# Shorter tail for the last unit: split second-norm statistics, fused scale and residual on the Vector engine, early residual load, output stored in two halves

A Trainium2 kernel in raw Bass, reviewed for correctness before it was run.

## The reference

~~~python
import numpy as np
import jax
import jax.numpy as jnp
def _softmax(x, axis=-1):
    return jax.nn.softmax(x, axis=axis)
def _gelu(x):
    return jax.nn.gelu(x, approximate=True)
def _silu(x):
    return jax.nn.silu(x)
def _sigmoid(x):
    return jax.nn.sigmoid(x)
def _layernorm(x, axis=-1, eps=1e-05):
    m = jnp.mean(x, axis=axis, keepdims=True)
    v = jnp.var(x, axis=axis, keepdims=True)
    return (x - m) / jnp.sqrt(v + eps)
def _scatter_add(tgt, idx, src, axis=0):
    return tgt.at[idx].add(src)
def _segment_sum(src, seg, n):
    return jax.ops.segment_sum(src, seg, n)
kernel_name = 'mk_adj_preln_d2_adj_r2_726514'
def setup_inputs(seed: int=0):
    np.random.seed(seed)
    _w = jnp.asarray
    def _rec_inputs():
        import jax
        import jax.numpy as jnp
        _gk = jax.random.key(seed)
        x = 7.22e-05 + 1 * jax.random.normal(jax.random.fold_in(_gk, 1), (128, 128, 256), jnp.float32)
        _w = (1.0 + jnp.arange(128, dtype=jnp.float32)) ** (-0.5)
        _w = _w / _w.mean()
        _pij = jnp.clip(0.03125 * _w[:, None] * _w[None, :], 0.0, 1.0)
        _a = jax.random.uniform(jax.random.fold_in(_gk, 2), (128, 128, 128)) < _pij
        adj = _a.astype(jnp.int32)
        return (x, adj)
    x, adj = _rec_inputs()
    def _L0_gnn_setup():
        import jax, jax.numpy as jnp
        import numpy as np
        ALPHA = 0.2
        NEG_INF = -1000000000.0
        key = jax.random.key(seed)
        k1, k2, k3, k4 = jax.random.split(key, 4)
        B, N, IN, OUT = (8, 1024, 256, 32)
        graph_input = jax.random.normal(k1, (B, N, IN), dtype=jnp.float32)
        adj = jax.random.randint(k2, (B, N, N), 0, 2, dtype=jnp.int32)
        W_fc = jax.random.normal(k3, (OUT, IN), dtype=jnp.float32) * (1.0 / np.sqrt(IN))
        W_attn = jax.random.normal(k4, (1, 2 * OUT), dtype=jnp.float32) * (1.0 / np.sqrt(2 * OUT))
        return {'graph_input': graph_input, 'adj': adj, 'W_fc': W_fc, 'W_attn': W_attn}
    _L0_gnn_all = _L0_gnn_setup()
    _L0_gnn_in = {k: v for k, v in _L0_gnn_all.items() if k in ('W_fc', 'W_attn')}
    del _L0_gnn_all
    def _L1_gnn_setup():
        import jax, jax.numpy as jnp
        import numpy as np
        L = 3
        D = 256
        B, N = (8, 512)
        EPS = 1e-05
        def layernorm(x, gamma, beta):
            mu = jnp.mean(x, axis=-1, keepdims=True)
            var = jnp.var(x, axis=-1, keepdims=True)
            return (x - mu) * jax.lax.rsqrt(var + EPS) * gamma + beta
        key = jax.random.key(seed)
        ks = jax.random.split(key, 12)
        s = 1.0 / np.sqrt(D)
        node_features = jax.random.normal(ks[0], (B, N, D), dtype=jnp.float32)
        adjacency_matrix = jax.random.randint(ks[1], (B, N, N), 0, 2, dtype=jnp.int32)
        return {'node_features': node_features, 'adjacency_matrix': adjacency_matrix, 'attn_w': jax.random.normal(ks[2], (L, 2 * D), dtype=jnp.float32) * (1.0 / np.sqrt(2 * D)), 'attn_b': jax.random.normal(ks[3], (L,), dtype=jnp.float32) * 0.01, 'W1': jax.random.normal(ks[4], (L, D, 4 * D), dtype=jnp.float32) * s, 'b1': jnp.zeros((L, 4 * D), dtype=jnp.float32), 'W2': jax.random.normal(ks[5], (L, 4 * D, D), dtype=jnp.float32) * (1.0 / np.sqrt(4 * D)), 'b2': jnp.zeros((L, D), dtype=jnp.float32), 'g1': jnp.ones((L, D), dtype=jnp.float32), 'beta1': jnp.zeros((L, D), dtype=jnp.float32), 'g2': jnp.ones((L, D), dtype=jnp.float32), 'beta2': jnp.zeros((L, D), dtype=jnp.float32)}
    _L1_gnn_all = _L1_gnn_setup()
    _L1_gnn_in = {k: v for k, v in _L1_gnn_all.items() if k in ('attn_w', 'attn_b', 'W1', 'b1', 'W2', 'b2', 'g1', 'beta1', 'g2', 'beta2')}
    del _L1_gnn_all
    return {'x': x, 'adj': adj, 'L0_gnn_W_fc': _L0_gnn_in['W_fc'], 'L0_gnn_W_attn': _L0_gnn_in['W_attn'], 'L1_gnn_attn_w': _L1_gnn_in['attn_w'], 'L1_gnn_attn_b': _L1_gnn_in['attn_b'], 'L1_gnn_W1': _L1_gnn_in['W1'], 'L1_gnn_b1': _L1_gnn_in['b1'], 'L1_gnn_W2': _L1_gnn_in['W2'], 'L1_gnn_b2': _L1_gnn_in['b2'], 'L1_gnn_g1': _L1_gnn_in['g1'], 'L1_gnn_beta1': _L1_gnn_in['beta1'], 'L1_gnn_g2': _L1_gnn_in['g2'], 'L1_gnn_beta2': _L1_gnn_in['beta2']}
def reference(x, adj, L0_gnn_W_fc, L0_gnn_W_attn, L1_gnn_attn_w, L1_gnn_attn_b, L1_gnn_W1, L1_gnn_b1, L1_gnn_W2, L1_gnn_b2, L1_gnn_g1, L1_gnn_beta1, L1_gnn_g2, L1_gnn_beta2):
    import jax
    import jax.numpy as jnp
    def _L0_gnn_ref(graph_input, adj, W_fc, W_attn):
        import jax, jax.numpy as jnp
        import numpy as np
        ALPHA = 0.2
        NEG_INF = -1000000000.0
        h = jnp.einsum('bni,oi->bno', graph_input, W_fc)
        out_dim = W_fc.shape[0]
        a1 = W_attn[0, :out_dim]
        a2 = W_attn[0, out_dim:]
        f1 = jnp.einsum('bno,o->bn', h, a1)
        f2 = jnp.einsum('bno,o->bn', h, a2)
        scores = jax.nn.leaky_relu(f1[:, :, None] + f2[:, None, :], negative_slope=ALPHA)
        scores = jnp.where(adj == 0, NEG_INF, scores)
        attn = jax.nn.softmax(scores, axis=2)
        h_prime = jnp.einsum('bnm,bmi->bni', attn, graph_input)
        return jax.nn.elu(h_prime)
    def _L1_gnn_ref(node_features, adjacency_matrix, attn_w, attn_b, W1, b1, W2, b2, g1, beta1, g2, beta2):
        import jax, jax.numpy as jnp
        import numpy as np
        L = 3
        D = 256
        B, N = (8, 512)
        EPS = 1e-05
        def layernorm(x, gamma, beta):
            mu = jnp.mean(x, axis=-1, keepdims=True)
            var = jnp.var(x, axis=-1, keepdims=True)
            return (x - mu) * jax.lax.rsqrt(var + EPS) * gamma + beta
        n = adjacency_matrix.shape[-1]
        mask = adjacency_matrix.astype(jnp.float32) + jnp.eye(n, dtype=jnp.float32) > 0
        x = node_features
        d = x.shape[-1]
        for l in range(attn_w.shape[0]):
            si = x @ attn_w[l, :d]
            sj = x @ attn_w[l, d:]
            scores = si[:, :, None] + sj[:, None, :] + attn_b[l]
            scores = jnp.where(scores >= 0, scores, 0.2 * scores)
            scores = jnp.where(mask, scores, -jnp.inf)
            attn = jax.nn.softmax(scores, axis=-1)
            agg = jnp.einsum('bij,bjd->bid', attn, x)
            h = layernorm(x + agg, g1[l], beta1[l])
            ff = jax.nn.gelu(h @ W1[l] + b1[l], approximate=False) @ W2[l] + b2[l]
            x = layernorm(h + ff, g2[l], beta2[l])
        return x
    h = jnp.maximum(_layernorm(x, axis=-1), 0.0)
    x = x + _L0_gnn_ref(h, adj, L0_gnn_W_fc, L0_gnn_W_attn)
    h = jnp.maximum(_layernorm(x, axis=-1), 0.0)
    x = x + _L1_gnn_ref(h, adj, L1_gnn_attn_w, L1_gnn_attn_b, L1_gnn_W1, L1_gnn_b1, L1_gnn_W2, L1_gnn_b2, L1_gnn_g1, L1_gnn_beta1, L1_gnn_g2, L1_gnn_beta2)
    return x
_drawn_inputs = setup_inputs
def setup_inputs(seed=0):
    import zlib
    import numpy as np
    out = dict(_drawn_inputs(seed))
    spreads = {'L1_gnn_b1': (0.0, 0.1),
     'L1_gnn_b2': (0.0, 0.1),
     'L1_gnn_g1': (1.0, 0.2),
     'L1_gnn_beta1': (0.0, 0.1),
     'L1_gnn_g2': (1.0, 0.2),
     'L1_gnn_beta2': (0.0, 0.1)}
    factors = {'L1_gnn_attn_b': 64.0}
    for name, (base, spread) in spreads.items():
        noise = np.random.default_rng([zlib.crc32(name.encode()), seed]).standard_normal(out[name].shape)
        drawn = base * np.exp(spread * noise) if base else spread * noise
        out[name] = jnp.asarray(drawn.astype(out[name].dtype))
    for name, factor in factors.items():
        out[name] = (out[name] * factor).astype(out[name].dtype)
    return out
~~~

## The kernel before

This version passed the check below.

Parts that the change does not touch are left out, as marked.

~~~python
from contextlib import ExitStack
import concourse.bass as bass
from concourse import mybir
ALU = mybir.AluOpType
ACT = mybir.ActivationFunctionType
AX = mybir.AxisListType.X
F32 = mybir.dt.float32
F32R = mybir.dt.float32r
BF16 = mybir.dt.bfloat16
I32 = mybir.dt.int32
P = 128
T = 4
EPS = 1e-5
SLOPE = 0.2
BIG = 2.0 ** 100
class Step:
    def __init__(self, s, off=0, off0=0):
        self.s, self.off, self.off0 = s, off, off0
    def nth(self, unit, per=1, j=None):
        return unit * per + (per if j is None else j) + self.off * per
    def nth0(self, group, per=1, j=None):
        return group * per + (per if j is None else j) + self.off0 * per
def build(nc, x, adj, w_fc, w_attn0, attn_w, attn_b, w1, b1, w2, b2, g1, beta1, g2, beta2, out):
    B, N, D = x.shape
    L = w1.shape[0]
    F = w1.shape[2]
    O = w_fc.shape[0]
    K1 = D // P
    C = F // P
    G = B // T
    CH = 8
    PER = L * CH
    FILL = 6
    U = L * G
    assert N == P and K1 == 2 and C == 8 and L == 3 and G % CH == 0
    def layer(n):
        return n % PER // CH
    def group(n):
# ... lines 39 to 42 left out
    xs_u = nc.dram_tensor("x_scratch", (L * G, P, T, D), F32, kind="Internal").ap()
    r_u = nc.dram_tensor("r_scratch", (G, P, T, D), F32, kind="Internal").ap()
    m_u = nc.dram_tensor("m_scratch", (G, P, T, P // 2), I32, kind="Internal").ap()
    ctx = ExitStack()
    with ctx:
        def sb(name, shape, dt=F32):
            return ctx.enter_context(nc.sbuf_tensor(name, shape, dt))
        def sem(name):
            return ctx.enter_context(nc.semaphore(name))
# ... lines 52 to 74 left out
        HC = C // 2
        with ExitStack() as stage:
            raw1 = [[stage.enter_context(nc.sbuf_tensor(f"raw1_{l}{k}", [P, F], F32)) for k in range(K1)]
                    for l in range(L)]
            raw2 = [[stage.enter_context(nc.sbuf_tensor(f"raw2_{l}{k}", [P, HC, D], F32)) for k in range(K1)]
# ... lines 80 to 130 left out
        bank = [ctx.enter_context(nc.psum_tensor(f"bank{i}", [P, 512], F32)) for i in range(4)]
# ... lines 132 to 134 left out
        ps_s = ctx.enter_context(nc.psum_tensor("ps_s", [P, T * P], F32))
        ps_s0 = ctx.enter_context(nc.psum_tensor("ps_s0", [P, T * P], F32))
        ps_u = [ctx.enter_context(nc.psum_tensor(f"ps_u{i}", [P, 512], F32)) for i in range(2)]
# ... lines 138 to 183 left out
        zt_ps = sem("zt_ps")
        zt_hi_ready = sem("zt_hi_ready")
        zt_lo_ready = sem("zt_lo_ready")
        ff1_done = sem("ff1_done")
        g_hi_ready = sem("g_hi_ready")
        gelu_done = sem("gelu_done")
        g_lo_ready = sem("g_lo_ready")
        ff2_done = sem("ff2_done")
        v_done = sem("v_done")
        st2_ready = sem("st2_ready")
        mv2_ready = sem("mv2_ready")
        ve2_ready = sem("ve2_ready")
        rs2_ready = sem("rs2_ready")
        nm2_ready = sem("nm2_ready")
        z2_ready = sem("z2_ready")
        xo_scaled = sem("xo_scaled")
        xo_shifted = sem("xo_shifted")
        xo_ready = sem("xo_ready")
        masks0_ready = sem("masks0_ready")
        dots0_ready = sem("dots0_ready")
        scores0_ready = sem("scores0_ready")
        max0_steps = sem("max0_steps")
        cc0_ready = sem("cc0_ready")
        e12_0_ready = sem("e12_0_ready")
        e0_ready = sem("e0_ready")
        rinv0_ready = sem("rinv0_ready")
        et0_ps = sem("et0_ps")
        et0_ready = sem("et0_ready")
        agg0_done = sem("agg0_done")
        elu_parts = sem("elu_parts")
        elu_sum = sem("elu_sum")
        x1_ready = sem("x1_ready")
        st3_ready = sem("st3_ready")
        mv3_ready = sem("mv3_ready")
        ve3_ready = sem("ve3_ready")
        rs3_ready = sem("rs3_ready")
        nm3_ready = sem("nm3_ready")
# ... lines 221 to 225 left out
        nm4_ready = sem("nm4_ready")
        h0_ready = sem("h0_ready")
        def live(u):
            return 0 <= u < U
# ... lines 230 to 261 left out
        def steps(eng, body, between):
# ... lines 263 to 271 left out
            for s in range(U - PER, U + 2):
                body(Step(s))
        def by_graph(eng, dst, src, other, op):
            for t in range(T):
                ins = eng.tensor_tensor(dst[:, t, :], src[:, t, :], other(t), op)
            return ins
        def affine(eng, st, u):
            l = layer(u)
            last = l == L - 1
            eng.wait_ge(z2_ready, st.nth(u))
            by_graph(eng, xo, xo, lambda t: g2_row[:, l, :], ALU.mult).then_inc(xo_scaled, 1)
            eng.wait_ge(xo_scaled, st.nth(u))
            by_graph(eng, xo, xo, lambda t: beta2_row[:, l, :], ALU.add).then_inc(xo_shifted if last else xo_ready, 1)
        def residual(eng, st, u):
            if layer(u) == L - 1:
                eng.wait_ge(xo_shifted, st.nth0(group(u)))
                eng.wait_ge(r_in, 16 * st.nth0(group(u)))
                by_graph(eng, xo, xo, lambda t: xin[1][:, t, :], ALU.add).then_inc(xo_ready, 1)
        block = ctx.enter_context(nc.Block())
        @block.sync
        def _(sp):
            def spread(v):
                return v.partition_broadcast(P)
            sp.dma_start(xin[0][:, :, :], x_u[0]).then_inc(xin_in, 16)
            sp.dma_start(x_rows(1)[:, :, :], x_u[1]).then_inc(x_odd_in, 16)
            sp.dma_start(wfc, w_fc).then_inc(attn_in, 16)
# ... lines 298 to 314 left out
            def other_weights():
                raw_weights(2)
                sp.dma_start(xo[:, 0:L, :], spread(b2)).then_inc(rows_in, 16)
                sp.dma_start(bb_row[:, :, :], spread(beta1)).then_inc(rows_in, 16)
                sp.dma_start(g1_row[:, :, :], spread(g1)).then_inc(rows_in, 16)
                sp.dma_start(g2_row[:, :, :], spread(g2)).then_inc(rows_in, 16)
                sp.dma_start(beta2_row[:, :, :], spread(beta2)).then_inc(rows_in, 16)
            def body(st):
                s = st.s
                v0, v1, v2, v3 = early(s), middle(s), late(s), end(s)
                if v3 is not None and v3 < CH:
                    sp.wait_ge(x1_ready, st.nth0(v3))
                    sp.dma_start(pick(r_u, st, v3), elu_r[:, :, :]).then_inc(r_out, 16)
                if v0 and not ahead(v0) and v0 not in (1, 2):
                    sp.wait_ge(h0_ready, st.nth0(v0 - 2 if v0 in (3, 4) else v0 - 1))
                    sp.dma_start(x_rows(v0)[:, :, :], pick(x_u, st, v0)).then_inc(
                        x_odd_in if v0 == 3 else xin_in, 32 if v0 == 4 else 16)
                if v0 == 1:
                    sp.wait_ge(h0_ready, st.nth0(0))
                    sp.dma_start(x_rows(2)[:, :, :], pick(x_u, st, 2)).then_inc(xin_in, 32)
                if v2 is not None and v2 < CH:
                    if v2:
                        sp.wait_ge(x1_ready, st.nth0(v2 - 1))
                    sp.dma_start(xin[1][:, :, :], pick(x_u, st, v2)).then_inc(xr_in, 16)
                if v0 is not None and s < 0:
                    if v0:
                        sp.wait_ge(masks0_ready, st.nth0(v0 - 1))
                        sp.wait_ge(masks_sum, st.nth0(v0 - 1))
                    sp.dma_start(adj_i[:, :, :], pick(adj_u, st, v0)).then_inc(adj_in, 16)
                if live(s + 3):
                    if live(s + 1):
                        sp.wait_ge(scores_ready, st.nth(s + 1))
                    first = layer(s + 3) == 0 and group(s + 3) < CH and s < PER
                    if first:
                        if live(s + 2):
                            sp.wait_ge(m_in, 16 * st.nth(s + 2))
                        sp.wait_ge(m_out, 16 * st.nth0(group(s + 3)))
                    sp.dma_start(m1[(s + 3) % 2][:, :, :].bitcast(I32), pick(m_u, st, group(s + 3))).then_inc(m_in, 16)
                    if layer(s + 3) == 0 and group(s + 3) == G - 1:
                        sp.wait_ge(h_out, 16 * st.nth0(group(s + 3) - CH))
                    if not first:
                        sp.wait_ge(u_done, st.nth(s + 1))
                        sp.dma_start(xb[(s + 3) % 2][:, :, :],
                                     pick(xs_u, st, layer(s + 3) * G + group(s + 3))).then_inc(x_in, 16)
                if live(s - 2):
                    if s >= PER and live(s + 4) and layer(s + 4) == 0 and group(s + 4) % CH == CH - 1:
                        sp.wait_ge(h_out, 16 * st.nth0(group(s + 4) - CH))
                    sp.wait_ge(xo_ready, st.nth(s - 2))
                    l, g = layer(s - 2), group(s - 2)
                    dst = pick(out_u, st, g) if l == L - 1 else pick(xs_u, st, (l + 1) * G + g)
                    sp.dma_start(dst, xo[:, :, :]).then_inc(y_out, 16)
                if live(s - 1) and layer(s - 1) == L - 1:
                    sp.dma_start(xin[1][:, :, :], pick(r_u, st, group(s - 1))).then_inc(r_in, 16)
                if v0 is not None and s >= 0:
                    if v0:
                        sp.wait_ge(masks0_ready, st.nth0(v0 - 1))
                        sp.wait_ge(masks_sum, st.nth0(v0 - 1))
                    sp.dma_start(adj_i[:, :, :], pick(adj_u, st, v0)).then_inc(adj_in, 16)
                if v3 is not None and v3 >= CH:
                    sp.wait_ge(r_out, 16 * st.nth0(v3))
                    sp.wait_ge(m_out, 16 * st.nth0(v3))
                    sp.wait_ge(x_made, st.nth0(v3))
                    sp.dma_start(pick(xs_u, st, v3), made(v3)[:, :, :]).then_inc(h_out, 16)
                if v1 is not None:
                    sp.wait_ge(masks_ready, st.nth0(v1))
                    sp.dma_start(pick(m_u, st, v1), m_new[:, :, :].bitcast(I32)).then_inc(m_out, 16)
                if v2 is not None and v2 >= CH:
                    sp.wait_ge(x1_ready, st.nth0(v2))
                    sp.dma_start(pick(r_u, st, v2), elu_r[:, :, :]).then_inc(r_out, 16)
                v = early(s + 1)
                if v is not None and ahead(v):
                    sp.dma_start(xin[0][:, :, :], pick(x_u, st, v)).then_inc(xin_in, 16)
            steps(sp, body, {-4: first_weights, -3: lambda: raw_weights(1), -2: other_weights})
            sp.wait_ge(y_out, 16 * U)
            sp.wait_ge(r_out, 16 * G)
            sp.wait_ge(h_out, 16 * (G - CH))
            sp.wait_ge(m_out, 16 * G)
        @block.tensor
        def _(pe):
            pe.wait_ge(attn_in, 16 * 2)
            for j in range(2):
                mm = pe.matmul(ps_s[:, j * D:(j + 1) * D], a_col[:, j:j + 1].to_broadcast((O, P)), wfc,
                               start=True, stop=True)
            mm.then_inc(v_ps, 1)
            def bias_shifts(l):
                pe.wait_ge(const_in, 16 * 3)
                pe.wait_ge(w_in[l], 16 * 2 * K1)
                for c in range(C):
                    for k in range(K1):
                        mm = pe.matmul(bank[3][:, l * C + c:l * C + c + 1], raw1[l][k][:, c * P:(c + 1) * P],
                                       beta1_col[:, l, k:k + 1], start=(k == 0), stop=(k == K1 - 1))
                mm.then_inc(b1_ps, 1)
            pe.wait_ge(ident_ready, 2)
            def score_rows(scores, mask, dot, done):
# ... lines 409 to 411 left out
                pe.matmul(scores[:, :], ident_b[:, :], mask.rearrange("p t m -> p (t m)"),
                          start=False, stop=True, skip_group_check=True).then_inc(done, 1)
            def turn_weights(dst, e, done):
                for t in range(T):
                    mm = pe.transpose(dst[:, t * P:(t + 1) * P], e[:, t, :], ident[:, :])
# ... lines 417 to 421 left out
            def body(st):
# ... lines 423 to 425 left out
                def hidden(c):
# ... lines 427 to 436 left out
                    if bank[turn[c]] in ps_y and c < 4 and live(s - 1):
                        pe.wait_ge(v_done, st.nth(s - 1, 2, turn[c] - 1))
                    if c >= 4:
                        low_done(pe, st, s, turn[:4].index(turn[c]))
# ... lines 441 to 540 left out
        def _(act):
# ... lines 542 to 548 left out
            def exps(e, scores, cols):
# ... lines 550 to 553 left out
                return a
            def normed(dst, src, rs, nm, function):
                for t in range(T):
                    a = act.activation(dst[:, t, :], src[:, t, :], function, bias=nm[:, t:t + 1], scale=rs[:, t:t + 1])
                return a
            def body(st):
# ... lines 560 to 567 left out
                def high_rows():
                    if live(s + 1):
                        act.wait_ge(zt_ps, st.nth(s + 1))
                        for k in range(K1):
                            src = fill_z[k] if s < 0 else ps_u[k]
                            act.activation(zt_hi[:, k, :], src[:, :], ACT.Copy).then_inc(zt_hi_ready, 1)
                def next_exps():
                    if live(s + 2):
                        act.wait_ge(cc_ready, st.nth(s + 2))
                        exps(e1, ps_s, cc).then_inc(e12_ready, 1)
                def first_exps():
                    if v1 is not None:
                        act.wait_ge(cc0_ready, st.nth0(v1))
                        if v1:
                            act.wait_ge(et0_ps, st.nth0(v1 - 1))
                        exps(e0, ps_s0, cc0).then_inc(e12_0_ready, 1)
                def first_rows():
                    if v0 is not None:
                        act.wait_ge(nm4_ready, st.nth0(v0))
                        if v0 >= 2:
                            act.wait_ge(agg0_done, st.nth0(v0 - 2, T))
                        if v0 >= CH + 2:
                            act.wait_ge(h_out, 16 * st.nth0(v0 - 2 - CH))
                        normed(h0[v0 % 2], x_rows(v0), rs4, nm4, ACT.Relu).then_inc(h0_ready, 1)
                def second_norm():
                    if live(s - 1):
                        act.wait_ge(nm2_ready, st.nth(s - 1))
                        if live(s - 2):
                            act.wait_ge(y_out, 16 * st.nth(s - 2))
                        normed(xo, vb, rs2, nm2, ACT.Identity).then_inc(z2_ready, 1)
                def first_norm():
                    if early_norm(s):
                        act.wait_ge(nm1_ready, st.nth(s + 1))
                        normed(ub, ub, rs1, nm1, ACT.Identity).then_inc(z_ready, 1)
                def make_rows():
                    if v3 is not None:
                        act.wait_ge(nm3_ready, st.nth0(v3))
                        if v3 < CH and live(s + 1):
                            act.wait_ge(u_done, st.nth(s + 1))
                        normed(made(v3), elu_r, rs3, nm3, ACT.Relu).then_inc(x_made, 1)
                def elus():
                    if v2 is not None:
                        act.wait_ge(rinv0_ready, st.nth0(v2))
                        if v2:
# ... lines 612 to 672 left out
        def _(dve):
            done = [0]
            def link(ins):
                done[0] += 1
                ins.then_inc(pro, 1)
                dve.wait_ge(pro, done[0])
            link(dve.memset(neg_half[:, :], -0.5))
            dve.wait_ge(v_ps, 1)
            link(dve.tensor_copy(v_row.rearrange("p a d -> p (a d)"), ps_s[:, :]))
            def low_halves(l):
                for k in range(K1):
                    dve.wait_ge(w_hi_ready, 2 * (K1 * l + k) + 1)
                    dve.scalar_tensor_tensor(out=w1_lo[:, l, k, :], in0=raw1[l][k][:, :],
                                             scalar=g1_col[:, l, k:k + 1], in1=w1_hi[:, l, k, :].bitcast(F32),
                                             op0=ALU.mult, op1=ALU.subtract).then_inc(w1_ready, 1)
            def rows():
                dve.wait_ge(b1_ps, L)
                dve.tensor_tensor(b1_eff.rearrange("p l c -> p (l c)"), bank[3][:, 0:L * C],
                                  b1_col.rearrange("p l c -> p (l c)"), ALU.add).then_inc(b1_ready, 1)
                dve.wait_ge(rows_in, 16 * 5)
                link(dve.tensor_tensor(bb_row[:, :, :], bb_row[:, :, :], xo[:, 0:L, :], ALU.add))
                link(dve.tensor_scalar(beta2_row[:, L - 1, :], beta2_row[:, L - 1, :], -1.0, None, ALU.add))
            def branch_biases(nth, u, scores, sm, dot, cols, per_head, steps_sem, ready):
# ... lines 696 to 698 left out
                else:
                    dve.tensor_scalar(sm[:, 1, :], dot[:, 0, :], per_head, None, ALU.add).then_inc(steps_sem, 1)
                dve.wait_ge(steps_sem, nth(u, 3, 1))
                dve.tensor_tensor(sm[:, 2, :], sm[:, 0, :], sm[:, 1, :], ALU.add).then_inc(steps_sem, 1)
                dve.wait_ge(steps_sem, nth(u, 3, 2))
                dve.scalar_tensor_tensor(out=sm[:, 3, :], in0=sm[:, 2, :], scalar=SLOPE, in1=sm[:, 2, :],
                                         op0=ALU.mult, op1=ALU.max).then_inc(steps_sem, 1)
                dve.wait_ge(steps_sem, nth(u, 3, 3))
                dve.tensor_tensor(cols[:, 0, :], sm[:, 1, :], sm[:, 3, :], ALU.subtract)
                dve.scalar_tensor_tensor(out=cols[:, 1, :], in0=sm[:, 1, :], scalar=SLOPE, in1=sm[:, 3, :],
                                         op0=ALU.mult, op1=ALU.subtract).then_inc(ready, 1)
            def weights(nth, u, e, scores, rs, ri, e12, e_done, r_done):
                dve.wait_ge(e12, nth(u))
                for t in range(T):
                    ins = dve.scalar_tensor_tensor(out=e[:, t, :], in0=e[:, t, :], scalar=1.0,
                                                   in1=scores[:, t * P:(t + 1) * P], op0=ALU.mult, op1=ALU.max,
                                                   accum_out=rs[:, t:t + 1])
                ins.then_inc(e_done, 1)
                dve.wait_ge(e_done, nth(u))
                dve.reciprocal(ri[:, :], rs[:, :]).then_inc(r_done, 1)
            def row_dots(nth, u, dot, rows, vec, ready, junk, graphs=range(T)):
                for t in graphs:
                    for j in range(2):
                        if t:
                            dve.wait_ge(ready, nth(u, 2 * T, 2 * t + j - 1))
                        dve.tensor_tensor_reduce(junk[:, j, :], rows[:, t, :], vec(j), 1.0, 0.0,
                                                 ALU.mult, ALU.add, dot[:, j, t:t + 1]).then_inc(ready, 1)
            def statistics(rows, st_t, ready):
                for t in range(T):
                    ins = dve.bn_stats(st_t[:, t, :], rows[:, t, :])
                ins.then_inc(ready, 1)
            def moments(st_t, mv, mv_ready):
                for t in range(T):
                    ins = dve.bn_aggr(mv[:, t, :], st_t[:, t, :])
                ins.then_inc(mv_ready, 1)
            def variance(nth, u, mv, ve, mv_ready, ve_ready):
                dve.wait_ge(mv_ready, nth(u))
                dve.tensor_scalar(ve[:, :], mv[:, :, 1], EPS, None, ALU.add).then_inc(ve_ready, 1)
            def shift(nth, u, mv, rs, nm, rs_ready, nm_ready):
                dve.wait_ge(rs_ready, nth(u))
                dve.scalar_tensor_tensor(out=nm[:, :], in0=mv[:, :, 0], scalar=-1.0, in1=rs[:, :],
                                         op0=ALU.mult, op1=ALU.mult).then_inc(nm_ready, 1)
            def body(st):
                s = st.s
                v0, v1, v2, v3 = early(s), middle(s), late(s), end(s)
                def g_low(c):
                    if live(s):
                        dve.wait_ge(gelu_done, st.nth(s, C, c + 1))
                        dve.tensor_tensor(g_lo[:, c, :], bank[turn[c]][:, :], g_hi[:, c, :].bitcast(F32),
                                          ALU.subtract).then_inc(g_lo_ready, 1)
                def first_biases():
                    if v1 is not None:
# ... lines 751 to 754 left out
                def mask_sums(v):
# ... lines 756 to 758 left out
                    dve.tensor_tensor(m_new[:, :, :], adj_i[:, :, :],
                                      eye_i[:, :].unsqueeze(1).to_broadcast((P, T, P)), ALU.add).then_inc(masks_sum, 1)
                def next_dots(graphs):
                    if live(s + 3):
# ... lines 763 to 775 left out
                def first_dots():
                    if v0 is not None:
                        dve.wait_ge(h0_ready, st.nth0(v0))
                        if live(s + 3) and s >= 0:
                            dve.wait_ge(dots_ready, st.nth(s + 3, 2 * T))
                        row_dots(st.nth0, v0, dots0, h0[v0 % 2], lambda j: v_row[:, j, :], dots0_ready, junk)
                def sum_rows():
                    if live(s + 1):
# ... lines 784 to 791 left out
                        for t in range(T):
                            if t % 2 == 0:
                                dve.wait_ge(agg_done, st.nth(s + 1, T, t + 2))
                            ins = dve.scalar_tensor_tensor(
                                out=ub[:, t, :], in0=(fill_a if s < 0 else ps_u)[t // 2][:, t % 2 * D:(t % 2 + 1) * D],
                                scalar=rinv[:, t:t + 1], in1=xb[(s + 1) % 2][:, t, :], op0=ALU.mult, op1=ALU.add)
                        ins.then_inc(u_done, 1)
                        dve.wait_ge(u_done, st.nth(s + 1))
                        statistics(ub, st1, st1_ready)
# ... lines 801 to 815 left out
                def first_norm():
                    if early_norm(s):
                        shift(st.nth, s + 1, mv1, rs1, nm1, rs1_ready, nm1_ready)
                    elif live(s + 1):
                        dve.wait_ge(rs1_ready, st.nth(s + 1))
                        for t in range(T):
                            ins = dve.tensor_scalar(ub[:, t, :], ub[:, t, :], mv1[:, t, 0:1], rs1[:, t:t + 1],
                                                    ALU.subtract, ALU.mult)
                        ins.then_inc(z_ready, 1)
                def input_statistics():
                    if v0 is not None:
# ... lines 827 to 846 left out
                def low_rows():
                    if live(s + 1):
                        for k in range(K1):
                            dve.wait_ge(zt_hi_ready, st.nth(s + 1, K1, k + 1))
                            src = fill_z[k] if s < 0 else ps_u[k]
                            ins = dve.tensor_tensor(zt_lo[:, k, :], src[:, :], zt_hi[:, k, :].bitcast(F32),
                                                    ALU.subtract)
                        ins.then_inc(zt_lo_ready, 1)
                def next_weights():
                    if live(s + 2):
                        weights(st.nth, s + 2, e1, ps_s, rsum, rinv, e12_ready, e_ready, rinv_ready)
                def first_weights():
                    if v1 is not None:
                        weights(st.nth0, v1, e0, ps_s0, rsum0, rinv0[v1 % 2], e12_0_ready, e0_ready, rinv0_ready)
                def input_shift():
                    if v0 is not None:
                        shift(st.nth0, v0, mv4, rs4, nm4, rs4_ready, nm4_ready)
                def made_shift():
                    if v3 is not None:
                        shift(st.nth0, v3, mv3, rs3, nm3, rs3_ready, nm3_ready)
                def elu_sums():
                    if v2 is not None:
                        for r in range(2):
                            dve.wait_ge(elu_parts, st.nth0(v2, 2, r + 1))
                            rows = elu_r[:, 2 * r:2 * r + 2, :].rearrange("p t d -> p (t d)")
                            ins = dve.scalar_tensor_tensor(out=rows, in0=ps_u[r][:, :], scalar=1.0, in1=rows,
                                                           op0=ALU.min, op1=ALU.add)
                        ins.then_inc(elu_sum, 1)
                def second_statistics():
                    if live(s - 1):
                        dve.wait_ge(v_done, st.nth(s - 1, 2))
                        statistics(vb, st2, st2_ready)
                        dve.wait_ge(st2_ready, st.nth(s - 1))
                def second_variance():
                    if live(s - 1):
                        moments(st2, mv2, mv2_ready)
                        variance(st.nth, s - 1, mv2, ve2, mv2_ready, ve2_ready)
                if s < 0:
                    sum_rows()
                    first_variance()
                    next_biases()
                    first_norm()
                    first_biases()
                    input_statistics()
                    input_variance()
                    made_variance()
                    input_shift()
                    next_weights()
                    first_weights()
                    made_shift()
                    low_rows()
                    first_dots()
                    elu_sums()
                    next_dots(range(T))
                    if sums_early:
                        mask_sums(v0)
                    if -4 <= s <= -2:
                        low_halves(s + 4)
                    return
                if live(s - 1):
                    dve.wait_ge(h_ready, st.nth(s - 1))
                    if live(s - 2):
                        dve.wait_ge(z2_ready, st.nth(s - 2))
                    for r in range(2):
                        dve.wait_ge(ff2_done, st.nth(s - 1, T, 2 * r + 2))
                        dve.tensor_tensor(vb[:, 2 * r:2 * r + 2, :], ps_y[r].rearrange("p (t d) -> p t d", d=D),
                                          hb[(s - 1) % 2][:, 2 * r:2 * r + 2, :], ALU.add).then_inc(v_done, 1)
                if v3 is not None and v3 < CH:
                    g_low(0)
                    sum_rows()
                    g_low(1)
                    first_variance()
                    next_biases()
                    g_low(2)
                    first_norm()
                    g_low(3)
                    made_variance()
                    g_low(4)
                    made_shift()
                    g_low(5)
                    input_statistics()
                    g_low(6)
                    input_variance()
                    g_low(7)
                    if v1 is not None and early_step(v1) >= 0:
                        mask_sums(v1)
                    low_rows()
# ... lines 934 to 940 left out
                    if live(s - 1):
                        shift(st.nth, s - 1, mv2, rs2, nm2, rs2_ready, nm2_ready)
                    first_dots()
                    elu_sums()
# ... lines 945 to 947 left out
                g_low(1)
                first_variance()
                next_biases()
                g_low(2)
                first_norm()
                g_low(3)
                input_statistics()
                g_low(4)
                g_low(5)
                second_statistics()
                g_low(6)
                second_variance()
                g_low(7)
                input_variance()
                if v1 is not None and early_step(v1) >= 0:
                    mask_sums(v1)
                low_rows()
                input_shift()
                if live(s - 1):
                    shift(st.nth, s - 1, mv2, rs2, nm2, rs2_ready, nm2_ready)
                if only_middle(s):
                    first_biases()
                next_dots(range(T // 2))
                made_variance()
                next_weights()
                made_shift()
                if not only_middle(s):
                    first_biases()
                next_dots(range(T // 2, T))
                elu_sums()
                first_weights()
                first_dots()
                if s - 2 == U - 1:
                    affine(dve, st, s - 2)
                    residual(dve, st, s - 2)
            steps(dve, body, {-3: lambda: dve.wait_ge(aw_in, 16 * 2), -1: rows})
        @block.gpsimd
        def _(pool):
            pool.memset(ident[:, :], 0.0).then_inc(zeroed, 1)
            pool.memset(ident_b[:, :], 0.0).then_inc(zeroed, 1)
            pool.wait_ge(zeroed, 2)
            for m in (ident, ident_b):
                pool.affine_select(out=m[:, :], in_=m[:, :], compare_op=ALU.not_equal, fill=1.0, base=0,
                                   pattern=[[-1, P]], channel_multiplier=1).then_inc(ident_ready, 1)
            pool.wait_ge(ident_ready, 2)
            pool.tensor_copy(eye_i[:, :], ident[:, :]).then_inc(ident_ready, 1)
            pool.wait_ge(ident_ready, 3)
            pool.wait_ge(pro, 1)
            def take_waits(j):
                pool.tensor_tensor(spare[:, j:j + 1], neg_half[:, 0:1], neg_half[:, 0:1], ALU.mult)
            def inverse_root(nth, u, ve, rs, ve_ready, rs_ready):
                pool.wait_ge(ve_ready, nth(u))
                pool.tensor_tensor(rs[:, :], ve[:, :], neg_half[:, :], ALU.pow).then_inc(rs_ready, 1)
            def low_halves(l):
                for k in range(K1):
                    pool.wait_ge(w_hi_ready, 2 * (K1 * l + k) + 2)
                    for c in range(HC):
                        ins = pool.tensor_tensor(w2_lo[:, l, k * HC + c, :], raw2[l][k][:, c, :],
                                                 w2_hi[:, l, k * HC + c, :].bitcast(F32), ALU.subtract)
                    ins.then_inc(w2_ready, 1)
            def body(st):
                s = st.s
# ... lines 1010 to 1013 left out
                def scaled_rows():
                    if live(s + 1):
                        l = layer(s + 1)
                        pool.wait_ge(z_ready, st.nth(s + 1))
                        if live(s - 1):
                            pool.wait_ge(v_done, st.nth(s - 1, 2))
                        h = hb[(s + 1) % 2]
                        by_graph(pool, h, ub, lambda t: g1_row[:, l, :], ALU.mult).then_inc(h_scaled, 1)
                        pool.wait_ge(h_scaled, st.nth(s + 1))
                        by_graph(pool, h, h, lambda t: bb_row[:, l, :], ALU.add).then_inc(h_ready, 1)
                def second_root():
                    if live(s - 1):
# ... lines 1026 to 1032 left out
                def mask():
                    if v1 is not None:
                        pool.wait_ge(masks_sum, st.nth0(v1))
                        take_waits(1)
                        pool.tensor_scalar(m_new[:, :, :], m_new[:, :, :], 0.0, -BIG,
                                           ALU.is_le, ALU.mult).then_inc(masks_ready, 1)
                def first_mask():
                    if v0 is not None:
# ... lines 1041 to 1044 left out
                        pool.tensor_scalar(m0[:, :, :], adj_i[:, :, :], 0.0, -BIG,
                                           ALU.is_equal, ALU.mult).then_inc(masks0_ready, 1)
                def residual_sum():
                    if v2 is not None:
                        pool.wait_ge(elu_sum, st.nth0(v2))
                        if v2 < CH:
                            pool.wait_ge(xr_in, 16 * st.nth0(v2))
                        by_graph(pool, elu_r, elu_r, lambda t: residual_x(v2)[:, t, :], ALU.add).then_inc(x1_ready, 1)
                if s < 0:
                    mask()
# ... lines 1055 to 1063 left out
                first_root()
                if v3 is not None and v3 < CH:
                    made_root()
                scaled_rows()
                if v3 is not None and v3 < CH:
                    input_root()
                    second_root()
                else:
                    second_root()
                    input_root()
                if v3 is not None and v3 >= CH:
                    made_root()
                mask()
                first_mask()
                residual_sum()
                if live(s - 1) and s - 1 < U - 1:
                    if live(s + 3):
                        pool.wait_ge(dots_ready, st.nth(s + 3, 2 * T))
                    if v0 is not None:
                        pool.wait_ge(dots0_ready, st.nth0(v0, 2 * T))
                    affine(pool, st, s - 1)
                    residual(pool, st, s - 1)
            steps(pool, body, {})
_INS = ["x", "adj", "L0_gnn_W_fc", "L0_gnn_W_attn", "L1_gnn_attn_w", "L1_gnn_attn_b", "L1_gnn_W1", "L1_gnn_b1",
        "L1_gnn_W2", "L1_gnn_b2", "L1_gnn_g1", "L1_gnn_beta1", "L1_gnn_g2", "L1_gnn_beta2"]
def kernel(**inputs):
    import numpy as np
    import concourse.bacc as bacc
    from concourse import mybir as mb
    from concourse.bass_utils import run_bass_kernel_spmd
    nc = bacc.Bacc("TRN2", target_bir_lowering=False, num_devices=1, dynamic_dma_scratch_size=1024)
    arrays, args = {}, []
    for name in _INS:
        a = np.ascontiguousarray(inputs[name])
        arrays[f"in_{name}"] = a
        args.append(nc.dram_tensor(f"in_{name}", a.shape, mb.dt.from_np(a.dtype), kind="ExternalInput").ap())
    out = nc.dram_tensor("out", inputs["x"].shape, mb.dt.float32, kind="ExternalOutput").ap()
    build(nc, *args, out)
    r = run_bass_kernel_spmd(nc, [arrays], core_ids=[0])
    return r.results[0]["out"]
~~~

## The change

The last unit has no later work to hide behind, so its path from feed-forward sum to store is shortened. Its statistics start on each half of `vb` as soon as that half is summed. The Scalar normalisation and the affine/residual passes become two fused Vector passes into the idle `ub`: centre and scale by `g2`, then multiply by `rs2` and add a prepared row. That row, residual plus `beta2`, is loaded into the idle `xin[0]` and summed on GpSimd one step earlier, and the result leaves in two stores so the first overlaps the second half's arithmetic.

~~~diff
--- before.py
+++ after.py
@@ -198,8 +198,12 @@
         z2_ready = sem("z2_ready")
         xo_scaled = sem("xo_scaled")
         xo_shifted = sem("xo_shifted")
         xo_ready = sem("xo_ready")
+        rest_in = sem("rest_in")
+        last_scaled = sem("last_scaled")
+        last_ready = sem("last_ready")
+        rest_ready = sem("rest_ready")
         masks0_ready = sem("masks0_ready")
         dots0_ready = sem("dots0_ready")
         scores0_ready = sem("scores0_ready")
         max0_steps = sem("max0_steps")
@@ -358,13 +362,24 @@
                                      pick(xs_u, st, layer(s + 3) * G + group(s + 3))).then_inc(x_in, 16)
                 if live(s - 2):
                     if s >= PER and live(s + 4) and layer(s + 4) == 0 and group(s + 4) % CH == CH - 1:
                         sp.wait_ge(h_out, 16 * st.nth0(group(s + 4) - CH))
-                    sp.wait_ge(xo_ready, st.nth(s - 2))
+                    if s - 2 == U - 1:
+                        sp.wait_ge(last_ready, 1)
+                    else:
+                        sp.wait_ge(xo_ready, st.nth(s - 2))
                     l, g = layer(s - 2), group(s - 2)
                     dst = pick(out_u, st, g) if l == L - 1 else pick(xs_u, st, (l + 1) * G + g)
-                    sp.dma_start(dst, xo[:, :, :]).then_inc(y_out, 16)
-                if live(s - 1) and layer(s - 1) == L - 1:
+                    if s - 2 == U - 1:
+                        sp.dma_start(dst[:, 0:2, :], ub[:, 0:2, :]).then_inc(y_out, 16)
+                        sp.wait_ge(last_ready, 2)
+                        sp.dma_start(dst[:, 2:4, :], ub[:, 2:4, :]).then_inc(y_out, 16)
+                    else:
+                        sp.dma_start(dst, xo[:, :, :]).then_inc(y_out, 16)
+                if s == U - 1:
+                    sp.wait_ge(h0_ready, G)
+                    sp.dma_start(xin[0][:, :, :], r_u[G - 1]).then_inc(rest_in, 16)
+                if live(s - 1) and layer(s - 1) == L - 1 and s < U:
                     sp.dma_start(xin[1][:, :, :], pick(r_u, st, group(s - 1))).then_inc(r_in, 16)
                 if v0 is not None and s >= 0:
                     if v0:
                         sp.wait_ge(masks0_ready, st.nth0(v0 - 1))
@@ -384,9 +399,9 @@
                 v = early(s + 1)
                 if v is not None and ahead(v):
                     sp.dma_start(xin[0][:, :, :], pick(x_u, st, v)).then_inc(xin_in, 16)
             steps(sp, body, {-4: first_weights, -3: lambda: raw_weights(1), -2: other_weights})
-            sp.wait_ge(y_out, 16 * U)
+            sp.wait_ge(y_out, 16 * (U + 1))
             sp.wait_ge(r_out, 16 * G)
             sp.wait_ge(h_out, 16 * (G - CH))
             sp.wait_ge(m_out, 16 * G)
         @block.tensor
@@ -589,9 +604,9 @@
                         if v0 >= CH + 2:
                             act.wait_ge(h_out, 16 * st.nth0(v0 - 2 - CH))
                         normed(h0[v0 % 2], x_rows(v0), rs4, nm4, ACT.Relu).then_inc(h0_ready, 1)
                 def second_norm():
-                    if live(s - 1):
+                    if live(s - 1) and s < U:
                         act.wait_ge(nm2_ready, st.nth(s - 1))
                         if live(s - 2):
                             act.wait_ge(y_out, 16 * st.nth(s - 2))
                         normed(xo, vb, rs2, nm2, ACT.Identity).then_inc(z2_ready, 1)
@@ -873,11 +888,26 @@
                                                            op0=ALU.min, op1=ALU.add)
                         ins.then_inc(elu_sum, 1)
                 def second_statistics():
                     if live(s - 1):
-                        dve.wait_ge(v_done, st.nth(s - 1, 2))
-                        statistics(vb, st2, st2_ready)
+                        if s < U:
+                            dve.wait_ge(v_done, st.nth(s - 1, 2))
+                            statistics(vb, st2, st2_ready)
                         dve.wait_ge(st2_ready, st.nth(s - 1))
+                def last_rows():
+                    dve.wait_ge(mv2_ready, U)
+                    for t in range(T):
+                        ins = dve.scalar_tensor_tensor(out=ub[:, t, :], in0=vb[:, t, :], scalar=mv2[:, t, 0:1],
+                                                       in1=g2_row[:, L - 1, :], op0=ALU.subtract, op1=ALU.mult)
+                    ins.then_inc(last_scaled, 1)
+                    dve.wait_ge(last_scaled, 1)
+                    dve.wait_ge(rest_ready, 1)
+                    dve.wait_ge(rs2_ready, U)
+                    for t in range(T):
+                        ins = dve.scalar_tensor_tensor(out=ub[:, t, :], in0=ub[:, t, :], scalar=rs2[:, t:t + 1],
+                                                       in1=xin[0][:, t, :], op0=ALU.mult, op1=ALU.add)
+                        if t % 2:
+                            ins.then_inc(last_ready, 1)
                 def second_variance():
                     if live(s - 1):
                         moments(st2, mv2, mv2_ready)
                         variance(st.nth, s - 1, mv2, ve2, mv2_ready, ve2_ready)
@@ -910,8 +940,14 @@
                     for r in range(2):
                         dve.wait_ge(ff2_done, st.nth(s - 1, T, 2 * r + 2))
                         dve.tensor_tensor(vb[:, 2 * r:2 * r + 2, :], ps_y[r].rearrange("p (t d) -> p t d", d=D),
                                           hb[(s - 1) % 2][:, 2 * r:2 * r + 2, :], ALU.add).then_inc(v_done, 1)
+                        if s == U:
+                            dve.wait_ge(v_done, 2 * U - 1 + r)
+                            for t in (2 * r, 2 * r + 1):
+                                ins = dve.bn_stats(st2[:, t, :], vb[:, t, :])
+                    if s == U:
+                        ins.then_inc(st2_ready, 1)
                 if v3 is not None and v3 < CH:
                     g_low(0)
                     sum_rows()
                     g_low(1)
@@ -962,9 +998,11 @@
                 if v1 is not None and early_step(v1) >= 0:
                     mask_sums(v1)
                 low_rows()
                 input_shift()
-                if live(s - 1):
+                if s == U:
+                    last_rows()
+                elif live(s - 1):
                     shift(st.nth, s - 1, mv2, rs2, nm2, rs2_ready, nm2_ready)
                 if only_middle(s):
                     first_biases()
                 next_dots(range(T // 2))
@@ -976,11 +1014,8 @@
                 next_dots(range(T // 2, T))
                 elu_sums()
                 first_weights()
                 first_dots()
-                if s - 2 == U - 1:
-                    affine(dve, st, s - 2)
-                    residual(dve, st, s - 2)
             steps(dve, body, {-3: lambda: dve.wait_ge(aw_in, 16 * 2), -1: rows})
         @block.gpsimd
         def _(pool):
             pool.memset(ident[:, :], 0.0).then_inc(zeroed, 1)
@@ -1080,8 +1115,11 @@
                     if live(s + 3):
                         pool.wait_ge(dots_ready, st.nth(s + 3, 2 * T))
                     if v0 is not None:
                         pool.wait_ge(dots0_ready, st.nth0(v0, 2 * T))
+                    if s == U - 1:
+                        pool.wait_ge(rest_in, 16)
+                        by_graph(pool, xin[0], xin[0], lambda t: beta2_row[:, L - 1, :], ALU.add).then_inc(rest_ready, 1)
                     affine(pool, st, s - 1)
                     residual(pool, st, s - 1)
             steps(pool, body, {})
 _INS = ["x", "adj", "L0_gnn_W_fc", "L0_gnn_W_attn", "L1_gnn_attn_w", "L1_gnn_attn_b", "L1_gnn_W1", "L1_gnn_b1",
~~~

## The check

The check is the build for the chip, then a run in the instruction-level simulator with its race detector on. The run must end, and the outputs must be finite and agree with the reference within bounds. The ways it can end:

A. it passes
B. a data race: two accesses to the same memory (SBUF, PSUM or DRAM) that nothing orders, a PSUM bank conflict among them
C. a semaphore race: a wait that different increments can meet, or an increment or clear that is not ordered with a wait and can change what the wait sees
D. deadlock or hang: instructions wait on each other for ever, whether the build finds the cycle, the simulator stops, or the run times out
E. NaN or inf turns up in an output or on the way
F. wrong values: finite, but they differ from the reference by more than the check allows
G. a read of memory that was never written or still holds another tile's data, or an access out of bounds
H. the build refuses the kernel: no space, an operand or instruction that the hardware rules do not allow, or a check of the builder such as low-precision accumulation
I. the chip stops the program with an error

## The review, before the run

The sizes are G = 32, U = 96 and PER = 24. The tail traces s = 72..97 with `Step(s)`, so `off` is 0. Unit 95 has layer 2 and group 31. The special cases fire at s = 95 (`s == U - 1`), s = 96 (`s == U`) and s = 97 (`s - 2 == U - 1`). Looped bodies should carry small s and not meet them.

**`xin[0]` reuse (least trusted, since `x_rows`, `residual_x` and `early` are partly out of view).**
- Scalar reads of input rows are closed by `sp.wait_ge(h0_ready, G)`. Vector statistics feed that chain through `nm4_ready`.
- If `residual_x` reads `xin[0]` for later groups, SP has already passed `sp.wait_ge(x1_ready, st.nth0(v2))` for group 31.
- The front end must be over by s = 76, where SP waits on `h_out` for the last group. The new load is at s = 95.
- The DRAM source `r_u[G - 1]` was written by a DMA. SP earlier passed `sp.wait_ge(r_out, 16 * st.nth0(v3))` with v3 = 31, which is 512, the full count.
- After the load, Pool waits `rest_in` 16 and adds `beta2_row` in place. Vector waits `rest_ready` 1.

**`ub` reuse.**
- Unit 95 is its last normal tenant, at s = 94. Pool's read ends before `h_ready` reaches 96, and Vector waits for that at the start of s = 96.
- If PE transposes from `ub`, the chain is `zt_ps`, then `zt_hi_ready`, then the Vector wait in `low_rows` at s = 94.
- Between the two new passes stands `dve.wait_ge(last_scaled, 1)`.
- SP reads columns 0:2 after `last_ready` 1 (raised at t = 1) and 2:4 after `last_ready` 2 (t = 3). The overlapping write is to disjoint rows.

**`vb`, `st2`, `mv2`, `rs2`.**
- `v_done` stands at 2·95+1 = 191 after the first half and 192 after the second. The waits `2 * U - 1 + r` are 191 and 192, so each `bn_stats` follows its sum.
- Rewriting `vb` is guarded by `z2_ready` 95, the Scalar read of unit 94.
- Old `st2` was consumed by `bn_aggr`, and Vector waited for that `mv2_ready`.
- `st2_ready` is still raised once for unit 95, on the last `bn_stats`. `second_statistics` skips its own copy and waits for 96.
- `mv2_ready` and `rs2_ready` both reach 96 = U. Pool's `second_root` at s = 96 is not changed by the diff.

**Removed work against remaining waits.**
- `z2_ready`, `nm2_ready`, `xo_scaled` and `xo_ready` now end at 95. Visible waits for 96 went with Scalar's `second_norm`, Vector's `affine`/`residual` and SP's `xo_ready` branch.
- At s = 97 the Vector block under `live(s - 1)` is skipped.
- `r_in` ends at 31 loads. Pool's last residual, group 30, asks for 16·31.
- `y_out` is 95·16 + 32 = 1552 = 16·97, which matches `16 * (U + 1)`. Scalar's last `y_out` wait is 16·94, before unit 94's store can be issued, so no newer increment can satisfy it early.

**Deadlock.**
- SP at s = 95 needs `xo_ready` 94, from Pool at s = 94. It then issues the `rest_in` and `r_in` loads.
- Pool at s = 95 needs `rest_in`, then `z2_ready` 95 from Scalar. Scalar needs the earlier `second_root` of the same Pool step and SP's store of unit 93.
- Pool then reaches s = 96 and serves `ve2_ready`. Vector waits for `rest_ready` and `rs2_ready` only after raising `ve2_ready`. There is no cycle.

**Numerics.** The old result was (v·rs − mean·rs)·g2 + beta2 + r. The new one is (v − mean)·g2·rs + (r + beta2). `beta2_row` for the last layer already carries the −1 that offsets the ELU's +1, and it is added once. Operand order matches the existing `scalar_tensor_tensor` uses.

**Build.** Four semaphores are added. The `[P, 2, D]` slices on both DMA sides agree, all operands start at partition 0, and GpSimd touches only SBUF. `ins` in `body` is assigned before use at s = 96.

The only residue is hidden code that might alias `xin[0]` or wait for a 96th increment.

A 89%, B 4%, C 1%, D 2%, E 0.5%, F 1.5%, G 0.5%, H 1%, I 0.5%.

Forecast: A.

## The result

The version passed the check. It also gave the right result on a Trainium2 chip.

## Which parts matter

Each of these was run through the same check:

- the change without its part at lines 362 to 388 (from `sp.wait_ge(xo_ready, st.nth(s - 2))`) of the kernel before: deadlocked ("DeadlockException: Deadlock detected! / simulate(): machine quiescent with 17 timeline(s) still parked — deadlock: /   core 0 I-1183: parked on SemWait { wait: SyncWait { sync_type: semaphore, id: 165, ant_name: Some("xo_ready"), wait_mode: sem_ge_imm, wait_value: Some(95), wait_reg: None }, receive_overhead_ns: 0 }")

## Why

The version passed the check, and its result on a Trainium2 chip was right. With G = 32 and U = 96, the special cases sit at s = 95, 96 and 97, and each unit raises a once-per-unit semaphore to its number plus one.

**The new load and its consumer.** This is the only place touched by a run with a part left out, and the part left out there also holds the two half stores and the closing `y_out` wait. In sync code order at s = 95, SP stores unit 93, then issues the `rest_in` load. At s = 96 it waits for `xo_ready` 95 before storing unit 94. In Pool code order at s = 95, `pool.wait_ge(rest_in, 16)` comes before `affine(pool, st, s - 1)`, and affine and residual for unit 94 raise `xo_ready` to 95.

With the sync part left out, nothing raises `rest_in`. By this count Pool stays at that wait and SP parks at s = 96. The tool's line shows a wait on `xo_ready` with value 95, which matches. It does not name Pool's wait.

In the full version the waits SP meets at s = 95 ahead of the load are `xo_ready` 94, raised by Pool at s = 94, and `h0_ready` 32. Neither depends on Pool's s = 95 body, so there is no cycle. Issuing the load at s = 96 behind the `xo_ready` 95 wait would close one (not run).

**The second circular candidate.** At s = 96 Vector waits for `rs2_ready` 96 inside `last_rows`, and Pool's root needs `ve2_ready` 96. Vector raises that in `second_variance()`, which comes earlier in its body. Calling `last_rows` first would hang (not run).

**Buffers.**
- `xin[0]`: `sp.wait_ge(h0_ready, G)` orders the load after Scalar's last read of input rows. Pool then waits for the load, and Vector waits for `rest_ready`.
- `ub`: Vector's `h_ready` wait, 96 at s = 96, follows Pool's last read of it. `dve.wait_ge(last_scaled, 1)` separates the two passes. The first store reads rows 0:2 after `last_ready` 1, while Vector may still write rows 2:4.
- `vb`: the waits `2 * U - 1 + r` are 191 and 192. `v_done` stood at 190 after unit 94, so each `bn_stats` follows its own half's sum. One lower would let the statistics read a half still being written (not run).

**Counts.** `xo_ready`, `z2_ready` and `nm2_ready` now end at 95, and the visible waits for 96 were removed with them. The condition `s < U` leaves 31 `r_in` loads; Pool's last residual, group 30, needs 16·31. `y_out` ends at 95·16 + 32 = 1552, equal to `16 * (U + 1)`. Leaving `16 * U` would not cover the last store (not run).

**Numbers.** (v − mean)·g2·rs + (r + beta2) is the old expression regrouped. The −1 in the last row of `beta2_row` enters once, through `rest_ready`'s sum.

**Not settled.** No run removes the `h0_ready`, `last_scaled` or `v_done` waits singly. The other hunks were not run without. Any gain in time is not shown.

## On a chip

The chip run settled the values for this version, but it does not show how much room each wait leaves. The Trainium skill (VectorE: DVE Perf Modes) reports stale same-engine reads on the chip when nothing is waited on, and here the `v_done`, `st2_ready` and `last_scaled` waits stand between those Vector passes. The Trainium skill (DMA: Bandwidth & Descriptors) says an intermediate count does not tell which of two DMAs sharing a semaphore has landed; the two half stores share `y_out`, and the code waits only for their full total.

## The review in hindsight

The forecast was right. The step that the run with a part left out bears on is the deadlock walk: "Pool at s = 95 needs `rest_in`, then `z2_ready` 95 from Scalar", together with the note that SP at s = 95 needs `xo_ready` 94 and then issues the loads. The run without the sync part parks on `xo_ready` 95, which is where that walk leads once the load is taken away.

The counts also hold when redone: 190 to 192 for `v_done`, 1552 for `y_out`, 31 loads for `r_in`. The review named `xin[0]` as the least trusted buffer because some of its users are in lines left out. The passing run, with the race detector on, answers that doubt for this version, which the visible lines could not close completely.

It put deadlock (2%) below a data race (4%). The one run with a part left out drops the whole sync-side change, so its deadlock says nothing against that ranking for the version as written.

## What to carry to other kernels

When the last trip of a pipeline gets its own path, list every semaphore whose final count changes and find each remaining wait on it, including the closing wait on the stores. Place any new load in its issuer's code order and check that no wait ahead of it depends on anything the consuming engine does after its own wait for that load. In the run above, with the sync-side part omitted, the tool named a wait on a semaphore of the ordinary path, which by the code order above lies downstream of the missing `rest_in` increment. Where two DMAs in flight share a semaphore and neither was issued behind a wait for the other, check that no wait relies on a count below their full total alone to show that one of them has landed.
